# A change to a kernel

A Trainium2 kernel in Tile for eight cores. Each change is traced through the code before it is run; then its result is given, and at the end why.

## The reference

~~~python
import numpy as np
import jax
import jax.numpy as jnp
def _softmax(x, axis=-1):
    return jax.nn.softmax(x, axis=axis)
def _gelu(x):
    return jax.nn.gelu(x, approximate=True)
def _silu(x):
    return jax.nn.silu(x)
def _sigmoid(x):
    return jax.nn.sigmoid(x)
def _layernorm(x, axis=-1, eps=1e-05):
    m = jnp.mean(x, axis=axis, keepdims=True)
    v = jnp.var(x, axis=axis, keepdims=True)
    return (x - m) / jnp.sqrt(v + eps)
def _scatter_add(tgt, idx, src, axis=0):
    return tgt.at[idx].add(src)
def _segment_sum(src, seg, n):
    return jax.ops.segment_sum(src, seg, n)
kernel_name = 'mk_adaln_d1_jaxref_r4_f0587b'
def setup_float32(seed: int=0):
    np.random.seed(seed)
    _w = jnp.asarray
    def _L0_attn_setup():
        import jax, jax.numpy as jnp
        import numpy as np
        B, S, E, H, P = (2, 512, 256, 16, 512)
        HD = E // H
        key = jax.random.key(0)
        ks = jax.random.split(key, 10)
        std = E ** (-0.5)
        x = jax.random.normal(ks[0], (B, S, E), jnp.float32)
        Wq = jax.random.normal(ks[1], (E, E), jnp.float32) * std
        Wk = jax.random.normal(ks[2], (E, E), jnp.float32) * std
        Wv = jax.random.normal(ks[3], (E, E), jnp.float32) * std
        Wo = jax.random.normal(ks[4], (E, E), jnp.float32) * std
        rel_key = jax.random.normal(ks[5], (P, HD), jnp.float32) * 0.02
        z = jnp.zeros((E,), jnp.float32)
        return {'x': x, 'Wq': Wq, 'bq': z, 'Wk': Wk, 'bk': z, 'Wv': Wv, 'bv': z, 'Wo': Wo, 'bo': z, 'rel_key': rel_key}
    _L0_attn_in = _L0_attn_setup()
    def _L0_ffn_setup():
        import jax, jax.numpy as jnp
        import numpy as np
        B, S, D, O, E, K = (2, 512, 256, 256, 8, 2)
        key = jax.random.key(0)
        ks = jax.random.split(key, 6)
        def w(k, shape, fan_in):
            return jax.random.normal(k, shape, jnp.float32) * fan_in ** (-0.5)
        return {'x': jax.random.normal(ks[0], (B, S, D), jnp.float32), 'gate_w': w(ks[1], (E, D), D), 'gate_b': jnp.zeros((E,), jnp.float32), 'w1': w(ks[2], (E, D, O), D), 'b1': jnp.zeros((E, O), jnp.float32), 'w2': w(ks[3], (E, O, O), O), 'b2': jnp.zeros((E, O), jnp.float32), 'w3': w(ks[4], (E, O, O), O), 'b3': jnp.zeros((E, O), jnp.float32)}
    _L0_ffn_in = _L0_ffn_setup()
    _L0_c = _w((lambda *s: np.random.randn(*s).astype(np.float32) * 0.05)(4, 256))
    _L0_wmod = _w((lambda *s: np.random.randn(*s).astype(np.float32) * 0.05)(256, 6 * 256) * 256 ** (-0.5))
    _d = {'L0_attn_x': _L0_attn_in['x'], 'L0_attn_Wq': _L0_attn_in['Wq'], 'L0_attn_bq': _L0_attn_in['bq'], 'L0_attn_Wk': _L0_attn_in['Wk'], 'L0_attn_bk': _L0_attn_in['bk'], 'L0_attn_Wv': _L0_attn_in['Wv'], 'L0_attn_bv': _L0_attn_in['bv'], 'L0_attn_Wo': _L0_attn_in['Wo'], 'L0_attn_bo': _L0_attn_in['bo'], 'L0_attn_rel_key': _L0_attn_in['rel_key'], 'L0_ffn_gate_w': _L0_ffn_in['gate_w'], 'L0_ffn_gate_b': _L0_ffn_in['gate_b'], 'L0_ffn_w1': _L0_ffn_in['w1'], 'L0_ffn_b1': _L0_ffn_in['b1'], 'L0_ffn_w2': _L0_ffn_in['w2'], 'L0_ffn_b2': _L0_ffn_in['b2'], 'L0_ffn_w3': _L0_ffn_in['w3'], 'L0_ffn_b3': _L0_ffn_in['b3'], 'L0_c': _L0_c, 'L0_wmod': _L0_wmod}
    _x0 = _d['L0_attn_x']
    _d['L0_attn_x'] = jax.random.normal(jax.random.fold_in(jax.random.key(0), 1), (4, 2048, 256), dtype=_x0.dtype)
    del _x0
    return _d
def reference_float32(L0_attn_x, L0_attn_Wq, L0_attn_bq, L0_attn_Wk, L0_attn_bk, L0_attn_Wv, L0_attn_bv, L0_attn_Wo, L0_attn_bo, L0_attn_rel_key, L0_ffn_gate_w, L0_ffn_gate_b, L0_ffn_w1, L0_ffn_b1, L0_ffn_w2, L0_ffn_b2, L0_ffn_w3, L0_ffn_b3, L0_c, L0_wmod):
    def _L0_attn_ref(x, Wq, bq, Wk, bk, Wv, bv, Wo, bo, rel_key):
        import jax, jax.numpy as jnp
        import numpy as np
        B, S, E, H, P = (2, 512, 256, 16, 512)
        HD = E // H
        b, s, e = x.shape
        p, hd = rel_key.shape
        h = e // hd
        scale = hd ** (-0.5)
        def split_heads(t):
            return t.reshape(b, s, h, hd).transpose(0, 2, 1, 3)
        q = split_heads(x @ Wq + bq)
        k = split_heads(x @ Wk + bk)
        v = split_heads(x @ Wv + bv)
        scores = jnp.einsum('bhid,bhjd->bhij', q, k)
        rel = jnp.einsum('bhid,pd->bhip', q, rel_key)
        i = jnp.arange(s)[:, None]
        j = jnp.arange(s)[None, :]
        rel_idx = jnp.clip(j - i + p - 1, 0, p - 1)
        bias = jnp.take_along_axis(rel, jnp.broadcast_to(rel_idx[None, None], (b, h, s, s)), axis=3)
        causal = j <= i
        logits = jnp.where(causal[None, None], (scores + bias) * scale, -jnp.inf)
        attn = jax.nn.softmax(logits, axis=-1)
        out = jnp.einsum('bhij,bhjd->bhid', attn, v)
        out = out.transpose(0, 2, 1, 3).reshape(b, s, e)
        return out @ Wo + bo
    def _L0_ffn_ref(x, gate_w, gate_b, w1, b1, w2, b2, w3, b3):
        import jax, jax.numpy as jnp
        import numpy as np
        B, S, D, O, E, K = (2, 512, 256, 256, 8, 2)
        probs = jax.nn.softmax(x @ gate_w.T + gate_b, axis=-1)
        _, topi = jax.lax.top_k(probs, K)
        onehot = jax.nn.one_hot(topi, E, dtype=probs.dtype)
        cw = jnp.einsum('bske,bsk->bse', onehot, probs[..., :K])
        out = jnp.zeros(x.shape[:2] + (O,), x.dtype)
        for e in range(E):
            h = jax.nn.relu(x @ w1[e] + b1[e])
            h = jax.nn.relu(h @ w2[e] + b2[e])
            h = h @ w3[e] + b3[e]
            out = out + cw[..., e:e + 1] * h
        return out
    x = L0_attn_x
    mod = (_silu(L0_c) @ L0_wmod).reshape(L0_c.shape[0], 6, 1, -1)
    sa, ca, ga, sb, cb, gb = (mod[:, 0], mod[:, 1], mod[:, 2], mod[:, 3], mod[:, 4], mod[:, 5])
    ga = (2 * (ga >= 0) - 1) * jnp.maximum(jnp.abs(ga), 0.25)
    gb = (2 * (gb >= 0) - 1) * jnp.maximum(jnp.abs(gb), 0.25)
    h = _layernorm(x, axis=-1) * (1 + ca) + sa
    x = x + ga * _L0_attn_ref(h, L0_attn_Wq, L0_attn_bq, L0_attn_Wk, L0_attn_bk, L0_attn_Wv, L0_attn_bv, L0_attn_Wo, L0_attn_bo, L0_attn_rel_key)
    h = _layernorm(x, axis=-1) * (1 + cb) + sb
    x = x + gb * _L0_ffn_ref(h, L0_ffn_gate_w, L0_ffn_gate_b, L0_ffn_w1, L0_ffn_b1, L0_ffn_w2, L0_ffn_b2, L0_ffn_w3, L0_ffn_b3)
    return x
_drawn_inputs = setup_float32
def setup_float32(seed=0):
    import zlib
    import numpy as np
    out = dict(_drawn_inputs(seed))
    spreads = {'L0_attn_bq': (0.0, 2.0),
     'L0_attn_bk': (0.0, 2.0),
     'L0_attn_bv': (0.0, 0.305),
     'L0_attn_bo': (0.0, 0.323),
     'L0_ffn_gate_b': (0.0, 0.611),
     'L0_ffn_b1': (0.0, 2.0),
     'L0_ffn_b2': (0.0, 2.0),
     'L0_ffn_b3': (0.0, 0.8)}
    factors = {'L0_attn_rel_key': 53.731, 'L0_ffn_w1': 2.689}
    for name, (base, spread) in spreads.items():
        noise = np.random.default_rng([zlib.crc32(name.encode()), seed]).standard_normal(out[name].shape)
        drawn = base * np.exp(spread * noise) if base else spread * noise
        out[name] = jnp.asarray(drawn.astype(out[name].dtype))
    for name, factor in factors.items():
        out[name] = (out[name] * factor).astype(out[name].dtype)
    return out
def setup_inputs():
    return {k: jnp.asarray(v).astype(jnp.bfloat16) for k, v in setup_float32(0).items()}
def reference(**inputs):
    out = reference_float32(**{k: v.astype(jnp.float32) for k, v in inputs.items()})
    return jax.tree.map(lambda v: v.astype(jnp.bfloat16), out)
~~~

## The kernel

This version passes the check below.

~~~python
from collections import deque
import concourse.bass as bass
import concourse.tile as tile
from concourse import mybir
AF = mybir.ActivationFunctionType
ALU = mybir.AluOpType
BF = mybir.dt.bfloat16
F32 = mybir.dt.float32
U32 = mybir.dt.uint32
I32 = mybir.dt.int32
PSUM = bass.MemoryType.PSUM
NT = 8
EPS = 1e-5
BIG = 3.0e38
def input_shard_spec():
    b = ("core_a", "core_b")
    return {"L0_attn_x": (b, None, None), "L0_c": (b, None)}
def bc(ap, axis, n):
    a = ap.unsqueeze(axis)
    shape = list(a.shape)
    shape[axis] = n
    return a.to_broadcast(shape)
def kernel(tc, ins, outs):
    nc = tc.nc
    V, S, G, PE = nc.vector, nc.scalar, nc.gpsimd, nc.tensor
    x = ins["L0_attn_x"]
    out = outs[0]
    rho_sp = nc.sync.partition_id() % 2
    rho_pool = nc.gpsimd.partition_id() % 2
    rho_dve = nc.vector.partition_id() % 2
    from contextlib import ExitStack
    with ExitStack() as es:
        pool = lambda name, bufs, **k: es.enter_context(tc.tile_pool(name=name, bufs=bufs, **k))
        cst = pool("cst", 1)
        wk = pool("wk", 2)
        pn = pool("pn", 2)
        pf = pool("pf", 24)
        psS = pool("psS", 3, space=PSUM)
        psM = pool("psM", 2, space=PSUM)
        def ps(shape, dt=F32, name="m"):
            return psM.tile(shape, dt, name=name, tag="m")
        ev = [nc.dram_tensor(f"ev{t}", [128, 8, 256], BF) for t in range(NT)]
        cwd = [nc.dram_tensor(f"cwd{t}", [8, 128], BF) for t in range(NT)]
        es.enter_context(tc.manual_schedule(engines={PE.engine, S.engine, V.engine, G.engine}))
        xn = {}
        def load_x(t):
            a = wk.tile([128, 2, 256], BF, name="xn", tag="xn", bufs=3)
            nc.sync.dma_start(out=a[:], in_=x[0, 256 * t:256 * t + 256, :].rearrange("(b p) f -> p b f", p=128))
            xn[t] = a
        def load(nm, shape, src, pl=cst, eng=nc.sync, **kw):
            a = pl.tile(shape, BF, name=nm, **kw)
            eng.dma_start(out=a[:], in_=src)
            return a
        load_x(0)
        cT = load("cT", [128, 2], ins["L0_c"][0, :].rearrange("(k p) -> p k", p=128), eng=nc.scalar)
        wm_src = ins["L0_wmod"][:, :].rearrange("(k p) o -> p k o", p=128)
        wmc = [load("wmod0", [128, 2, 512], wm_src[:, :, 0:512], pf, nc.scalar, tag="F")]
        rk = ins["L0_attn_rel_key"]
        rkt = load("rkt", [128, 4, 16], rk[:, :].rearrange("(b p) d -> p b d", p=128))
        R0 = load("R0", [128, 16], rk[0:1, :].to_broadcast([128, 16]))
        wsrc = lambda nm: ins["L0_attn_" + nm][:, :].rearrange("(k p) o -> p k o", p=128)
        Wk = load("Wk", [128, 2, 256], wsrc("Wk"))
        Wq = load("Wq", [128, 2, 256], wsrc("Wq"), eng=nc.scalar)
        bqT = load("bqT", [128, 2], ins["L0_attn_bq"][:].rearrange("(j p) -> p j", p=128), eng=nc.scalar)
        Wv = load("Wv", [128, 2, 256], wsrc("Wv"))
        load_x(1)
        NB = 34
        stk = cst.tile([NB, 128], BF, name="stk")
        nc.sync.dma_start(out=stk[0:16, :], in_=ins["L0_ffn_b1"][:, :].rearrange("e (k p) -> (e k) p", p=128))
        nc.sync.dma_start(out=stk[16:32, :], in_=ins["L0_ffn_b2"][:, :].rearrange("e (k p) -> (e k) p", p=128))
        nc.sync.dma_start(out=stk[32:34, :], in_=ins["L0_attn_bv"][:].rearrange("(k p) -> k p", p=128))
        for i in (1, 2):
            wmc.append(load(f"wmod{i}", [128, 2, 512], wm_src[:, :, 512 * i:512 * i + 512], pf, tag="F"))
        Wo = load("Wo", [128, 2, 256], wsrc("Wo"))
        bo = load("bo", [128, 256], ins["L0_attn_bo"][None, :].to_broadcast([128, 256]))
        xo = cst.tile([128, NT, 256], BF, name="xo")
        nc.sync.dma_start(
            out=xo[:].unsqueeze(2),
            in_=x[0].rearrange("(t n two) f -> n t two f", two=2, t=NT)[:, :, bass.ds(rho_sp, 1), :])
        load_x(2)
        gw = load("gw", [8, 256], ins["L0_ffn_gate_w"][:, :])
        gb8 = load("gb8", [128, 8], ins["L0_ffn_gate_b"][None, :].to_broadcast([128, 8]))
        W = {}
        for i in (1, 2, 3):
            W[i] = cst.tile([128, 8, 2, 256], BF, name=f"w{i}")
            for e in range(0, 8, 2):
                nc.sync.dma_start(out=W[i][:, e:e + 2],
                                  in_=ins[f"L0_ffn_w{i}"][e:e + 2].rearrange("e (k p) o -> p e k o", p=128))
        b3 = load("b3", [8, 256], ins["L0_ffn_b3"][:, :])
        def wmod(k, lo, n):
            assert lo % 512 + n <= 512
            return wmc[lo // 512][:, k, lo % 512:lo % 512 + n]
        idf = cst.tile([128, 128], F32, name="idf")
        V.memset(idf[:], 1.0)
        G.affine_select(out=idf[:], in_=idf[:], pattern=[[-1, 128]], compare_op=ALU.is_equal, fill=0.0,
                        base=0, channel_multiplier=1)
        idb = cst.tile([128, 128], BF, name="idb")
        G.tensor_copy(idb[:], idf[:])
        mhalf = cst.tile([128, 2], F32, name="mhalf")
        V.memset(mhalf[:], -0.5)
        ii = cst.tile([128, 1], I32, name="ii")
        G.iota(ii[:], pattern=[[0, 1]], base=0, channel_multiplier=1)
        i2 = cst.tile([128, 1], I32, name="i2")
        V.tensor_scalar(i2[:], ii[:], 4, 1, ALU.logical_shift_right, ALU.bitwise_and)
        par = cst.tile([128, 2], F32, name="par")
        for c in range(2):
            V.tensor_scalar(par[:, c:c + 1], i2[:], c, None, ALU.is_equal)
        RTp = cst.tile([128, 832], BF, name="RTp")
        V.memset(RTp[:, 0:160], 0.0)
        V.memset(RTp[:, 672:832], 0.0)
        sel8 = cst.tile([128, 8, 8, 16], BF, name="sel8")
        G.tensor_copy(sel8[:], bc(idb[:].rearrange("p (i d) -> p i d", d=16), 2, 8))
        i3 = cst.tile([128, 1], I32, name="i3")
        V.tensor_scalar(i3[:], ii[:], 4, None, ALU.logical_shift_right)
        i4 = cst.tile([128, 16, 8], I32, name="i4")
        G.iota(i4[:], pattern=[[0, 16], [1, 8]], base=0, channel_multiplier=0)
        mask8 = cst.tile([128, 128], BF, name="mask8")
        V.tensor_tensor(mask8[:], i3[:].to_broadcast([128, 128]), i4[:].rearrange("p a b -> p (a b)"), ALU.is_equal)
        def late_early():
            W0 = cst.tile([128, 130], F32, name="W0")
            G.memset(W0[:], 1.0)
            G.affine_select(out=W0[:], in_=W0[:], pattern=[[1, 130]], compare_op=ALU.is_ge, fill=0.0,
                            base=0, channel_multiplier=-1)
            G.tensor_copy(msk[:], W0[:, bass.ds(rho_pool, 64, 2)])
            for b0, b1 in ((0, 2), (2, 16)):
                G.memset(Vh[:, b0:b1, :, 16:17], 1.0)
                G.memset(Vh[:, b0:b1, 16, 0:16], 0.0)
            G.iota(iota8[:], pattern=[[1, 8]], base=0, channel_multiplier=0, allow_small_or_imprecise_dtypes=True)
        msk = cst.tile([128, 64], BF, name="msk")
        Kt = cst.tile([128, 2, 2048], BF, name="Kt")
        Vt = cst.tile([128, 16, 17 * 17], BF, name="Vt")
        Vh = Vt[:].rearrange("p b (h d) -> p b h d", d=17)
        iota8 = cst.tile([128, 8], F32, name="iota8")
        silb = cst.tile([128, 2], BF, name="silb")
        mA = cst.tile([128, 4], F32, name="mA")
        T = cst.tile([128, 768], BF, name="T")
        QZ, B8 = {}, {}
        def modmm(p, lo, n):
            for m in range(n):
                for k in range(2):
                    PE.matmul(p[:, m:m + 1], wmod(k, lo + 128 * m, 128), silb[:, k:k + 1],
                              start=(k == 0), stop=(k == 1))
        def ln(srcs, dst, t0=False):
            nb = len(srcs)
            mv = wk.tile([128, nb, 2], F32, name="mv", tag="mv", bufs=3)
            for b in range(nb):
                st = wk.tile([128, 6], F32, name="st", tag="st", bufs=4)
                V.bn_stats(st[:], srcs[b])
                V.bn_aggr(mv[:, b, :], st[:])
            ve = wk.tile([128, nb], F32, name="ve", tag="ve", bufs=3)
            rs = wk.tile([128, nb], F32, name="rs", tag="rs", bufs=3)
            G.tensor_scalar(ve[:], mv[:, :, 1], EPS, None, ALU.add)
            G.tensor_tensor(rs[:], ve[:], mhalf[:, 0:nb], ALU.pow)
            def fin():
                for b in range(nb):
                    V.tensor_scalar(dst[b], srcs[b], mv[:, b, 0:1], rs[:, b:b + 1], ALU.subtract, ALU.mult)
            return fin
        def proj_tasks(t):
            st = {}
            first = t == 0
            def a():
                if t + 2 < NT and t > 0:
                    load_x(t + 2)
                xh = wk.tile([128, 2, 256], BF, name="xh", tag="xh")
                st["fin"] = ln([xn[t][:, b, :] for b in range(2)], [xh[:, b, :] for b in range(2)])
                st["xh"] = xh
            def a2():
                st["fin"]()
            def b():
                xh = st["xh"]
                p = ps([128, 2, 2, 128], BF, name="pxT")
                for k in range(2):
                    for b in range(2):
                        PE.transpose(p[:, k, b, :], xh[:, b, 128 * k:128 * k + 128], idb[:])
                hT = wk.tile([128, 2, 256], BF, name="hT", tag="hT")
                for k in range(2):
                    src = p[:, k].rearrange("p b n -> p (b n)")
                    if first and k == 1:
                        S.activation(hT[:, k, :], src, AF.Identity, bias=mA[:, k:k + 1], scale=mA[:, 2 + k:3 + k])
                    else:
                        V.tensor_scalar(hT[:, k, :], src, mA[:, 2 + k:3 + k], mA[:, k:k + 1], ALU.mult, ALU.add)
                hq = wk.tile([128, 2, 128], BF, name="hq", tag="hq")
                V.tensor_copy(hq[:], hT[:, :, bass.ds(rho_dve, 128, 2)])
                st["hT"], st["hq"] = hT, hq
            def kk():
                hT = st["hT"]
                p = ps([128, 2, 256], name="pK")
                for j in range(2):
                    for k in range(2):
                        PE.matmul(p[:, j, :], Wk[:, k, 128 * j:128 * j + 128], hT[:, k, :],
                                  start=(k == 0), stop=(k == 1))
                if first:
                    S.copy(Kt[:, :, 256 * t:256 * t + 256], p[:])
                else:
                    V.tensor_copy(Kt[:, :, 256 * t:256 * t + 256], p[:])
            def q():
                hq = st["hq"]
                p = ps([128, 2, 128], name="pQ")
                for j in range(2):
                    for k in range(2):
                        PE.matmul(p[:, j, :], Wq[:, k, 128 * j:128 * j + 128], hq[:, k, :], start=(k == 0), stop=(k == 1))
                Q = wk.tile([128, 2, 128], BF, name="Q", tag="Q")
                V.tensor_tensor(Q[:], p[:], bc(bqT[:], 2, 128), ALU.add)
                st["Q"] = Q
                QZ[t] = wk.tile([128, 2, 2, 128], BF, name="QZ", tag="QZ")
                for c in range(2):
                    V.tensor_scalar(QZ[t][:, c], Q[:], par[:, c:c + 1], None, ALU.mult)
            def s8(r):
                def f():
                    if r == 0:
                        B8[t] = wk.tile([128, 4, 2, 2, 128], BF, name="B8", tag="B8")
                    p = ps([128, 2, 256], name="pS8")
                    for c in range(2):
                        PE.matmul(p[:, c, :], sel8[:, 2 * r + c].rearrange("p a d -> p (a d)"),
                                  st["Q"][:].rearrange("p j n -> p (j n)"), start=True, stop=True)
                    V.tensor_tensor(B8[t][:, r].rearrange("p c j n -> p (c j) n"),
                                    p[:].rearrange("p c (j n) -> p (c j) n", j=2), bc(mask8[:], 1, 4), ALU.mult)
                return f
            def v():
                hT = st["hT"]
                p = ps([128, 2, 256], name="pV")
                for b in range(2):
                    for k in range(2):
                        PE.matmul(p[:, b, :], hT[:, k, 128 * b:128 * b + 128], Wv[:, k, :],
                                  start=(k == 0), stop=(k == 1))
                V.tensor_copy(Vh[:, 2 * t:2 * t + 2, 0:16, 0:16], p[:].rearrange("p b (h d) -> p b h d", h=16))
            return [(a, 0.0), (a2, 0.0), (b, 0.3), (q, .25)], [(kk, .45), (s8(0), .23), (s8(1), .23), (v, .45), (s8(2), .23), (s8(3), .23)]
        PN, PF = {}, {}
        def steps(t):
            nn = min(5, 2 * t + 1)
            out = [("far", kb) for kb in range(2 * t - 4)]
            out.append(("half", nn))
            return out + [("near", d) for d in range(nn - 1, -1, -1)]
        def scores(t, kind, i):
            s = [psS.tile([128, 2, 4, 128], F32, name="s", tag="s") for _ in range(2)]
            if kind == "far":
                ops = [(i, slice(0, 128), slice(0, 128))]
            else:
                ops = [(2 * t + u - i, slice(64 * u, 64 * u + 64), slice(64 - 64 * u, 128 - 64 * u))
                       for u in ([1] if kind == "half" else [1, 0])]
            bias = kind == "near" or (kind == "half" and i <= 4)
            for j in range(2):
                for kb, qs, os in ops:
                    for r in range(4):
                        PE.matmul(s[r // 2][:, r % 2].rearrange("p (c j) n -> p c j n", c=2)[:, :, j, os],
                                  Kt[32 * r:32 * r + 32, j, 128 * kb:128 * kb + 128],
                                  QZ[t][32 * r:32 * r + 32, :, j, qs],
                                  start=(j == 0 and kb == ops[0][0]), stop=not bias, tile_position=(32 * r, 0),
                                  skip_group_check=True)
            if bias:
                for a in range(8):
                    w0 = 640 - 16 * a - 128 * i
                    for r in range(4):
                        o = s[r // 2][:, r % 2].rearrange("p m (u n) -> p m u n", u=2)
                        b = B8[t][:, r].rearrange("p c j (u n) -> p (c j) u n", u=2)
                        for u in ([1] if kind == "half" else [None]):
                            if u is None:
                                PE.matmul(o[:, :, :, 8 * a:8 * a + 8], T[:, w0:w0 + 128], b[:, :, ::-1, 8 * a:8 * a + 8],
                                          start=False, stop=True, skip_group_check=True)
                            else:
                                PE.matmul(o[:, :, 0, 8 * a:8 * a + 8], T[:, w0:w0 + 128], b[:, :, 1, 8 * a:8 * a + 8],
                                          start=False, stop=True, skip_group_check=True)
            for X in range(2):
                if kind == "far":
                    pt = pf.tile([128, 8, 128], BF, name="F", tag="F")
                    PF.setdefault((t, i), []).append(pt)
                    S.activation(pt[:].rearrange("p a n -> p (a n)"), s[X][:].rearrange("p r m n -> p (r m n)"),
                                 AF.Exp, scale=0.25)
                    continue
                if (t, X) not in PN:
                    PN[t, X] = pn.tile([128, 8, 6 * 128], BF, name="N", tag="N")
                dst = PN[t, X]
                src = s[X][:].rearrange("p r m n -> p (r m) n")
                if kind == "half":
                    S.activation(dst[:, :, 128 * i + 64:128 * i + 128], src[:, :, 0:64], AF.Exp, scale=0.25)
                else:
                    S.activation(dst[:, :, 128 * i + 64:128 * i + 192], src, AF.Exp, scale=0.25)
                    if i == 0:
                        v = dst[:, :, 64:192].rearrange("p a (u n) -> p a u n", u=2)
                        V.tensor_tensor(v, v, bc(bc(msk[:], 1, 2), 1, 8), ALU.mult)
        OT = {}
        def pv_tasks(t):
            def f(m):
                def g():
                    c, j = m // 2, m % 2
                    if m == 0:
                        OT[t] = wk.tile([128, 4, 128], BF, name="OT", tag="OT")
                    o = ps([128, 128], name="pO")
                    top = 2 * t + 1
                    for kb in range(top + 1):
                        far = kb < 2 * t - 4
                        qs = slice(64, 128) if kb == top else slice(0, 128)
                        for r in range(4):
                            h = 8 * j + 2 * r + c
                            if far:
                                mov = PF[t, kb][r // 2][:, 4 * (r % 2) + m, :]
                            else:
                                sl = top - kb
                                mov = PN[t, r // 2][:, 4 * (r % 2) + m, 128 * sl + qs.start:128 * sl + 128]
                            PE.matmul(o[32 * r:32 * r + 32, qs], Vt[:, kb, 17 * h:17 * h + 32], mov,
                                      start=(kb == 0), stop=(kb >= top - 1), tile_position=(0, 32 * r),
                                      skip_group_check=True)
                    V.tensor_copy(OT[t][:, m, :], o[:])
                return g
            return [(f(m), .2 + .06 * (2 * t + 2)) for m in range(4)]
        D = {}
        def late_consts():
            def a():
                p = ps([128, NB], BF, name="pst")
                PE.transpose(p[:], stk[:], idb[0:NB, 0:NB])
                bT = cst.tile([128, NB], BF, name="bT")
                V.tensor_copy(bT[:], p[:])
                D["bT"] = bT
                p = ps([128, 4], name="pmB")
                modmm(p, 768, 4)
                mB = cst.tile([128, 4], F32, name="mB")
                V.tensor_copy(mB[:, 0:2], p[:, 0:2])
                V.tensor_scalar(mB[:, 2:4], p[:, 2:4], 1.0, None, ALU.add)
                D["mB"] = mB
            def gate(nm, lo):
                def f():
                    p = ps([128, 256], name="pg")
                    for k in range(2):
                        PE.matmul(p[:], silb[:, k:k + 1].to_broadcast([128, 128]), wmod(k, lo, 256),
                                  start=(k == 0), stop=(k == 1))
                    s = wk.tile([128, 256], F32, name="gs", tag="gs", bufs=1)
                    V.tensor_scalar(s[:], p[:], 0.0, None, ALU.is_ge)
                    g = cst.tile([128, 256], F32, name=nm)
                    V.scalar_tensor_tensor(g[:], p[:], 0.25, s[:], ALU.max, ALU.mult)
                    V.tensor_scalar(s[:], p[:], 0.0, None, ALU.is_lt)
                    a = wk.tile([128, 256], F32, name="gabs", tag="gabs", bufs=1)
                    V.scalar_tensor_tensor(a[:], p[:], -0.25, s[:], ALU.min, ALU.mult)
                    G.tensor_tensor(g[:], g[:], a[:], ALU.add)
                    D[nm] = g
                return f
            def b():
                bT = D["bT"]
                p = ps([128, 256], name="pbo")
                for k in range(2):
                    PE.matmul(p[:], bT[:, 32 + k:33 + k].to_broadcast([128, 128]), Wo[:, k, :],
                              start=(k == 0), stop=(k == 1))
                s = wk.tile([128, 256], F32, name="bos", tag="gs", bufs=1)
                V.tensor_tensor(s[:], p[:], bo[:], ALU.add)
                D["gbo"] = cst.tile([128, 256], F32, name="gbo")
                V.tensor_tensor(D["gbo"][:], s[:], D["ga"][:], ALU.mult)
                p = ps([128, 2, 8], BF, name="pgw")
                for k in range(2):
                    PE.transpose(p[:, k, :], gw[:, 128 * k:128 * k + 128], idb[0:8, 0:8])
                D["gwT"] = cst.tile([128, 2, 8], F32, name="gwT")
                V.tensor_copy(D["gwT"][:], p[:])
            return [(a, .6), (gate("ga", 512), .3), (b, .4), (gate("gb", 1280), .3)]
        def late_moe():
            def a():
                bT = D["bT"]
                nb1 = cst.tile([128, 8, 2], BF, name="nb1")
                V.tensor_scalar(nb1[:].rearrange("p e k -> p (e k)"), bT[:, 0:16], -1.0, None, ALU.mult)
                D["nb1"] = nb1
                p = ps([128, 8, 2], name="pb2")
                for e in range(8):
                    for m in range(2):
                        for k in range(2):
                            PE.matmul(p[:, e, m:m + 1], W[2][:, e, k, 128 * m:128 * m + 128],
                                      bT[:, 2 * e + k:2 * e + k + 1], start=(k == 0), stop=(k == 1))
                b2p = cst.tile([128, 8, 2], F32, name="b2p")
                V.tensor_tensor(b2p[:].rearrange("p e m -> p (e m)"), p[:].rearrange("p e m -> p (e m)"),
                                bT[:, 16:32], ALU.add)
                nb2 = cst.tile([128, 8, 2], F32, name="nb2")
                V.tensor_scalar(nb2[:], b2p[:], -1.0, None, ALU.mult)
                D["nb2"] = nb2
                ZB = cst.tile([128, 8, 2, 8], BF, name="ZB")
                G.memset(ZB[:], 0.0)
                for e in range(8):
                    G.tensor_copy(ZB[:, e, :, e], b2p[:, e, :])
                D["ZB"] = ZB
            def b():
                p = ps([8, 256], name="pb3")
                for e in range(8):
                    for k in range(2):
                        PE.matmul(p[:], D["ZB"][:, e, k, :], W[3][:, e, k, :],
                                  start=(e == 0 and k == 0), stop=(e == 7 and k == 1))
                b3p = cst.tile([8, 256], BF, name="b3p")
                V.tensor_tensor(b3p[:], p[:], b3[:], ALU.add)
                D["b3p"] = b3p
            return [(a, 1.8), (b, 1.7)]
        X2, H2, CWB, CWT = {}, {}, {}, {}
        def post_tasks(t):
            st = {}
            def a():
                p = ps([128, 2, 2, 4, 32], BF, name="pOt")
                for m in range(4):
                    PE.transpose(p[:, m // 2, m % 2].rearrange("p r c -> p (r c)"), OT[t][:, m, :], idb[:])
                rl = wk.tile([128, 2, 2, 4], F32, name="rl", tag="rl")
                V.reciprocal(rl[:].rearrange("p c j r -> p (c j) r"), p[:, :, :, :, 16].rearrange("p c j r -> p (c j) r"))
                at = wk.tile([128, 2, 4, 2, 16], BF, name="at", tag="at")
                for j in range(2):
                    V.tensor_tensor(at[:, j].rearrange("p r c d -> p c r d"), p[:, :, j, :, 0:16],
                                    bc(rl[:, :, j], 3, 16), ALU.mult)
                st["at"] = at
                xb = wk.tile([128, 256], F32, name="xb", tag="xb")
                G.tensor_tensor(xb[:], xo[:, t, :], D["gbo"][:], ALU.add)
                st["xb"] = xb
            def b():
                af = st["at"][:].rearrange("p j r c d -> p (j r c d)")
                p = ps([128, 2, 128], BF, name="paT")
                for k in range(2):
                    PE.transpose(p[:, k, :], af[:, 128 * k:128 * k + 128], idb[:])
                aT = wk.tile([128, 2, 128], BF, name="aT", tag="aT")
                V.tensor_copy(aT[:], p[:])
                st["aT"] = aT
            def c():
                p = ps([128, 256], name="pWo")
                for k in range(2):
                    PE.matmul(p[:], st["aT"][:, k, :], Wo[:, k, :], start=(k == 0), stop=(k == 1))
                tmp = wk.tile([128, 256], F32, name="tmp", tag="tmp", bufs=1)
                V.tensor_tensor(tmp[:], p[:], D["ga"][:], ALU.mult)
                X2[t] = wk.tile([128, 256], F32, name="x2", tag="x2", bufs=6)
                V.tensor_tensor(X2[t][:], tmp[:], st["xb"][:], ALU.add)
                xh = wk.tile([128, 256], F32, name="xh2", tag="xh2")
                st["fin"] = ln([X2[t][:]], [xh[:]])
                st["xh"] = xh
            def c2():
                st["fin"]()
            def d():
                p = ps([128, 2, 128], name="ph2")
                for k in range(2):
                    PE.transpose(p[:, k, :], st["xh"][:, 128 * k:128 * k + 128], idf[:])
                h32 = wk.tile([128, 2, 128], F32, name="h32", tag="h32")
                for k in range(2):
                    V.tensor_scalar(h32[:, k, :], p[:, k, :], D["mB"][:, 2 + k:3 + k], D["mB"][:, k:k + 1],
                                    ALU.mult, ALU.add)
                g0, n, _ = grp[t]
                if t == g0:
                    H2[g0] = wk.tile([128, 2, 256], BF, name="h2T", tag="h2T", bufs=3)
                G.tensor_copy(H2[g0][:, :, 128 * (t - g0):128 * (t - g0) + 128], h32[:])
                st["h32"] = h32
            def e():
                p = ps([128, 8], name="pgate")
                for k in range(2):
                    PE.matmul(p[:], st["h32"][:, k, :], D["gwT"][:, k, :], start=(k == 0), stop=(k == 1))
                lg = wk.tile([128, 8], F32, name="lg", tag="lg")
                V.tensor_tensor(lg[:], p[:], gb8[:], ALU.add)
                mx = wk.tile([128, 8], F32, name="mx", tag="mx")
                V.max(mx[:], lg[:])
                nm = wk.tile([128, 1], F32, name="nm", tag="nm")
                V.tensor_scalar(nm[:], mx[:, 0:1], -1.0, None, ALU.mult)
                ix = wk.tile([128, 8], U32, name="ix", tag="ix")
                V.max_index(ix[:], mx[:], lg[:])
                ixf = wk.tile([128, 2], F32, name="ixf", tag="ixf")
                V.tensor_copy(ixf[:], ix[:, 0:2])
                ex = wk.tile([128, 8], F32, name="ex", tag="ex")
                sm = wk.tile([128, 1], F32, name="sm", tag="sm")
                S.activation(ex[:], lg[:], AF.Exp, bias=nm[:], accum_out=sm[:])
                st.update(ex=ex, sm=sm, ixf=ixf)
            def e2():
                ex, sm, ixf = st["ex"], st["sm"], st["ixf"]
                rc = wk.tile([128, 1], F32, name="rc", tag="rc")
                V.reciprocal(rc[:], sm[:])
                pr = wk.tile([128, 2], F32, name="pr", tag="pr")
                V.tensor_scalar(pr[:], ex[:, 0:2], rc[:], None, ALU.mult)
                c1 = wk.tile([128, 8], F32, name="c1", tag="c1")
                V.tensor_scalar(c1[:], iota8[:], ixf[:, 0:1], pr[:, 0:1], ALU.is_equal, ALU.mult)
                c2 = wk.tile([128, 8], F32, name="c2", tag="c2")
                V.tensor_scalar(c2[:], iota8[:], ixf[:, 1:2], pr[:, 1:2], ALU.is_equal, ALU.mult)
                cw = wk.tile([128, 8], BF, name="cw", tag="cw")
                V.tensor_tensor(cw[:], c1[:], c2[:], ALU.add)
                st["cw"] = cw
            def f():
                p = ps([8, 128], BF, name="pcw")
                PE.transpose(p[:], st["cw"][:], idb[:])
                CWT[t] = wk.tile([8, 128], BF, name="cwT", tag="cwT", bufs=8)
                V.tensor_copy(CWT[t][:], p[:])
                g0, n, _ = grp[t]
                if t == g0:
                    CWB[g0] = wk.tile([128, 8, 256], BF, name="cwb", tag="cwb", bufs=2)
                nc.sync.dma_start(out=cwd[t][:, :], in_=CWT[t][:])
                nc.sync.dma_start(out=CWB[g0][:, :, 128 * (t - g0):128 * (t - g0) + 128],
                                  in_=cwd[t][:, :].unsqueeze(0).to_broadcast([128, 8, 128]))
            return [(a, .4), (b, .2), (c, .3), (c2, 0.), (d, .5), (e, .2), (e2, 0.), (f, .1)]
        grp = {}
        for g0, n in ((0, 2), (2, 2), (4, 2), (6, 1), (7, 1)):
            for t in range(g0, g0 + n):
                grp[t] = (g0, n, 2 // n)
        def moe_tasks(t0):
            _, n, ne = grp[t0]
            nt = 128 * n
            h1, h2 = {}, {}
            def layer(i, e0, src):
                p = ps([128, ne, 2, nt], name=f"pl{i}")
                for ee in range(ne):
                    for m in range(2):
                        for k in range(2):
                            PE.matmul(p[:, ee, m, :], W[i][:, e0 + ee, k, 128 * m:128 * m + 128], src(ee, k),
                                      start=(k == 0), stop=(k == 1))
                return p[:].rearrange("p e m n -> p (e m) n")
            def relu(dst, p, nb, e0):
                V.tensor_tensor(dst[:].rearrange("p e m n -> p (e m) n"), p,
                                bc(nb[:, e0:e0 + ne, :].rearrange("p e m -> p (e m)"), 2, nt), ALU.max)
            def l1(e0):
                def f():
                    p = layer(1, e0, lambda ee, k: H2[t0][:, k, 0:nt])
                    h1[e0] = wk.tile([128, ne, 2, nt], BF, name="h1", tag="h1", bufs=4)
                    relu(h1[e0], p, D["nb1"], e0)
                return f
            def l2(e0):
                def f():
                    p = layer(2, e0, lambda ee, k: h1[e0][:, ee, k, :])
                    hh = wk.tile([128, ne, 2, nt], BF, name="hh", tag="hh", bufs=2)
                    relu(hh, p, D["nb2"], e0)
                    h2[e0] = wk.tile([128, ne, 2, nt], BF, name="h2", tag="h2", bufs=9)
                    G.tensor_tensor(h2[e0][:], hh[:], bc(CWB[t0][:, e0:e0 + ne, 0:nt], 2, 2), ALU.mult)
                return f
            st = {}
            def l3(t, part):
                ts = slice(128 * (t - t0), 128 * (t - t0) + 128)
                def f():
                    if part == 0:
                        st[t] = ps([128, 256], name="pl3")
                    p = st[t]
                    for e in range(4 * part, 4 * part + 4):
                        for k in range(2):
                            PE.matmul(p[:], h2[e // ne * ne][:, e % ne, k, ts], W[3][:, e, k, :],
                                      start=(e == 0 and k == 0), stop=False)
                    if part == 0:
                        return
                    PE.matmul(p[:], CWT[t][:], D["b3p"][:], start=False, stop=True)
                    y = wk.tile([128, 256], F32, name="y", tag="y", bufs=1)
                    V.tensor_tensor(y[:], p[:], D["gb"][:], ALU.mult)
                    mine = wk.tile([128, 256], BF, name="mine", tag="mine")
                    V.tensor_tensor(mine[:], y[:], X2[t][:], ALU.add)
                    st["mine", t] = mine
                return f
            def send(t):
                def f():
                    inc = cc.remote_dma_broadcast_einops(ev[t][:, :, :], st["mine", t][:], remote_sem=cc.sems[t],
                                                         repeat="R p f -> S p R f")
                    cc.wait_inc(cc.sems[t], inc, acquire=[ev[t][:, :, :]])
                    nc.sync.dma_start(
                        out=out[:, 256 * t:256 * t + 256, :].rearrange("b (p r) f -> p b r f", r=2),
                        in_=ev[t][:, :, :].rearrange("p (b r) f -> p b r f", r=2))
                return f
            C = .46
            E = list(range(0, 8, ne))
            q = [(l1(E[0]), C), (l1(E[1]), C)]
            for i in range(2, len(E)):
                q += [(l1(E[i]), C), (l2(E[i - 2]), C)]
            q += [(l2(E[-2]), C), (l2(E[-1]), C)]
            for t in range(t0, t0 + n):
                q += [(l3(t, 0), .9), (l3(t, 1), .95), (send(t), 0.)]
            return q
        th = cst.tile([128, 2], F32, name="th")
        S.activation(th[:], cT[:], AF.Tanh, scale=0.5)
        sil = cst.tile([128, 2], F32, name="sil")
        pr0, pr1 = proj_tasks(0), proj_tasks(1)
        pr0, qr0 = pr0
        pr1, qr1 = pr1
        pr0[0][0]()
        V.tensor_scalar(sil[:], th[:], 1.0, 0.5, ALU.add, ALU.mult)
        V.tensor_tensor(silb[:], sil[:], cT[:], ALU.mult)
        pr0[1][0]()
        p = ps([128, 4], name="pmA")
        modmm(p, 0, 4)
        V.tensor_copy(mA[:, 0:2], p[:, 0:2])
        V.tensor_scalar(mA[:, 2:4], p[:, 2:4], 1.0, None, ALU.add)
        NTd = wk.tile([128, 4, 8, 16], BF, name="NTd", tag="NTd", bufs=1)
        V.tensor_tensor(NTd[:], bc(rkt[:], 2, 8), bc(bc(R0[:], 1, 8), 1, 4), ALU.subtract)
        p = ps([128, 4, 128], BF, name="pT")
        for b in range(4):
            PE.transpose(p[:, b, :], NTd[:, b].rearrange("p a d -> p (a d)"), idb[:])
        S.copy(RTp[:, 160:672], p[:].rearrange("p b n -> p (b n)"))
        for c in range(8):
            nc.sync.dma_start(out=T[16 * c:16 * c + 16, :],
                              in_=RTp[16 * c:16 * c + 16, bass.ds(31 - 2 * c - rho_sp, 768)])
        pr0[2][0]()
        pr0[3][0]()
        qr0[0][0]()
        for i in (1, 2, 4, 5):
            qr0[i][0]()
        pr1[0][0]()
        late_early()
        cc = es.enter_context(tc.collective(replica_groups=[list(range(8))], shared_outs=[ev[t][:, :, :] for t in range(NT)], sems=NT))
        moe, pv, post, proj, proj2, late = deque(), deque(), deque(), deque(), deque(), deque()
        proj2.append(qr0[3])
        proj.extend(pr1[1:])
        pend2 = qr1
        SLOT = 2.0
        for t in range(NT):
            todo = steps(t)
            nfar = max(0, 2 * t - 4)
            if t > 0:
                pv.extend(pv_tasks(t - 1))
                post.extend(post_tasks(t - 1))
                if t > 1:
                    proj2.extend(pend2)
                    pend2 = []
                if t + 1 < NT:
                    a, b = proj_tasks(t + 1)
                    proj.extend(a)
                    if t > 1:
                        pend2 = b
                    else:
                        proj.extend(b)
            else:
                proj.extend(pend2)
                pend2 = []
            if t == 1:
                late.extend(late_consts())
            if t == 2:
                late.extend(late_moe())
            def run(q):
                f, c = q.popleft()
                f()
                used[0] += c
            for i, (kind, arg) in enumerate(todo):
                used = [0.0]
                if kind != "far":
                    while pv:
                        run(pv)
                if kind == "near" or (kind == "half" and arg <= 4):
                    while proj2 and t > 0:
                        run(proj2)
                scores(t, kind, arg)
                left = len(todo) - i
                budget = SLOT - {"far": .35, "half": .35, "near": 1.4}[kind]
                for _ in range(-(-len(proj2) // max(1, nfar + 1 - i))):
                    run(proj2)
                if pv:
                    run(pv)
                    while pv and used[0] + pv[0][1] < budget:
                        run(pv)
                for _ in range(-(-len(proj) // left)):
                    run(proj)
                if post and not pv and not (late and t == 1):
                    run(post)
                    if len(post) > left:
                        run(post)
                if late:
                    run(late)
                while moe and used[0] + .5 * moe[0][1] < budget:
                    run(moe)
                    if post and not pv and used[0] < budget and len(post) > left:
                        run(post)
            for q in (proj, pv, late, post):
                while q:
                    run(q)
            if t > 0 and grp[t - 1][0] + grp[t - 1][1] == t:
                moe.extend(moe_tasks(grp[t - 1][0]))
        pv.extend(pv_tasks(NT - 1))
        post.extend(post_tasks(NT - 1))
        while pv:
            pv.popleft()[0]()
        while post or moe:
            if post:
                post.popleft()[0]()
            for _ in range(2):
                if moe:
                    moe.popleft()[0]()
        for f, _ in moe_tasks(NT - 1):
            f()
~~~

## The check

Each version is built for the chip and then run in the instruction-level simulator with its race detector on. The run must end, and the outputs must be finite and agree with the reference within bounds. A version can fail by a data race, a semaphore race, a deadlock, NaN or inf, wrong values, a read of memory that it has not written, or a refusal by the build. The simulator fills memory that was never written with NaN and refuses most reads of bytes that still belong to an earlier tile. Tile gives a tile its slot at its first write; tiles of one tag take their slots in the order in which the code first writes them, while other ready work may be reordered; a deadlock over slots is found when the kernel is built.

## Change 1, to the kernel above

~~~diff
--- before.py
+++ after.py
@@ -63,33 +63,34 @@
         Wq = load("Wq", [128, 2, 256], wsrc("Wq"), eng=nc.scalar)
         bqT = load("bqT", [128, 2], ins["L0_attn_bq"][:].rearrange("(j p) -> p j", p=128), eng=nc.scalar)
         Wv = load("Wv", [128, 2, 256], wsrc("Wv"))
-        load_x(1)
         NB = 34
-        stk = cst.tile([NB, 128], BF, name="stk")
-        nc.sync.dma_start(out=stk[0:16, :], in_=ins["L0_ffn_b1"][:, :].rearrange("e (k p) -> (e k) p", p=128))
-        nc.sync.dma_start(out=stk[16:32, :], in_=ins["L0_ffn_b2"][:, :].rearrange("e (k p) -> (e k) p", p=128))
-        nc.sync.dma_start(out=stk[32:34, :], in_=ins["L0_attn_bv"][:].rearrange("(k p) -> k p", p=128))
-        for i in (1, 2):
-            wmc.append(load(f"wmod{i}", [128, 2, 512], wm_src[:, :, 512 * i:512 * i + 512], pf, tag="F"))
-        Wo = load("Wo", [128, 2, 256], wsrc("Wo"))
-        bo = load("bo", [128, 256], ins["L0_attn_bo"][None, :].to_broadcast([128, 256]))
-        xo = cst.tile([128, NT, 256], BF, name="xo")
-        nc.sync.dma_start(
-            out=xo[:].unsqueeze(2),
-            in_=x[0].rearrange("(t n two) f -> n t two f", two=2, t=NT)[:, :, bass.ds(rho_sp, 1), :])
-        load_x(2)
-        gw = load("gw", [8, 256], ins["L0_ffn_gate_w"][:, :])
-        gb8 = load("gb8", [128, 8], ins["L0_ffn_gate_b"][None, :].to_broadcast([128, 8]))
-        W = {}
-        for i in (1, 2, 3):
-            W[i] = cst.tile([128, 8, 2, 256], BF, name=f"w{i}")
-            for e in range(0, 8, 2):
-                nc.sync.dma_start(out=W[i][:, e:e + 2],
-                                  in_=ins[f"L0_ffn_w{i}"][e:e + 2].rearrange("e (k p) o -> p e k o", p=128))
-        b3 = load("b3", [8, 256], ins["L0_ffn_b3"][:, :])
         def wmod(k, lo, n):
             assert lo % 512 + n <= 512
             return wmc[lo // 512][:, k, lo % 512:lo % 512 + n]
+        L, W = {}, {}
+        def bulk_loads():
+            load_x(1)
+            stk = L['stk'] = cst.tile([NB, 128], BF, name="stk")
+            nc.sync.dma_start(out=stk[0:16, :], in_=ins["L0_ffn_b1"][:, :].rearrange("e (k p) -> (e k) p", p=128))
+            nc.sync.dma_start(out=stk[16:32, :], in_=ins["L0_ffn_b2"][:, :].rearrange("e (k p) -> (e k) p", p=128))
+            nc.sync.dma_start(out=stk[32:34, :], in_=ins["L0_attn_bv"][:].rearrange("(k p) -> k p", p=128))
+            for i in (1, 2):
+                wmc.append(load(f"wmod{i}", [128, 2, 512], wm_src[:, :, 512 * i:512 * i + 512], pf, tag="F"))
+            Wo = L['Wo'] = load("Wo", [128, 2, 256], wsrc("Wo"))
+            bo = L['bo'] = load("bo", [128, 256], ins["L0_attn_bo"][None, :].to_broadcast([128, 256]))
+            xo = L['xo'] = cst.tile([128, NT, 256], BF, name="xo")
+            nc.sync.dma_start(
+                out=xo[:].unsqueeze(2),
+                in_=x[0].rearrange("(t n two) f -> n t two f", two=2, t=NT)[:, :, bass.ds(rho_sp, 1), :])
+            load_x(2)
+            gw = L['gw'] = load("gw", [8, 256], ins["L0_ffn_gate_w"][:, :])
+            gb8 = L['gb8'] = load("gb8", [128, 8], ins["L0_ffn_gate_b"][None, :].to_broadcast([128, 8]))
+            for i in (1, 2, 3):
+                W[i] = cst.tile([128, 8, 2, 256], BF, name=f"w{i}")
+                for e in range(0, 8, 2):
+                    nc.sync.dma_start(out=W[i][:, e:e + 2],
+                                      in_=ins[f"L0_ffn_w{i}"][e:e + 2].rearrange("e (k p) o -> p e k o", p=128))
+            b3 = L['b3'] = load("b3", [8, 256], ins["L0_ffn_b3"][:, :])
         idf = cst.tile([128, 128], F32, name="idf")
         V.memset(idf[:], 1.0)
         G.affine_select(out=idf[:], in_=idf[:], pattern=[[-1, 128]], compare_op=ALU.is_equal, fill=0.0,
@@ -226,6 +227,7 @@
                 V.tensor_copy(Vh[:, 2 * t:2 * t + 2, 0:16, 0:16], p[:].rearrange("p b (h d) -> p b h d", h=16))
             return [(a, 0.0), (a2, 0.0), (b, 0.3), (q, .25)], [(kk, .45), (s8(0), .23), (s8(1), .23), (v, .45), (s8(2), .23), (s8(3), .23)]
         PN, PF = {}, {}
+        deferred = []
         def steps(t):
             nn = min(5, 2 * t + 1)
             out = [("far", kb) for kb in range(2 * t - 4)]
@@ -248,9 +250,9 @@
                                   start=(j == 0 and kb == ops[0][0]), stop=not bias, tile_position=(32 * r, 0),
                                   skip_group_check=True)
             if bias:
-                for a in range(8):
+                for a, r in [(a, 2 * X + r) for X in range(2) for a in range(8) for r in range(2)]:
                     w0 = 640 - 16 * a - 128 * i
-                    for r in range(4):
+                    if True:
                         o = s[r // 2][:, r % 2].rearrange("p m (u n) -> p m u n", u=2)
                         b = B8[t][:, r].rearrange("p c j (u n) -> p (c j) u n", u=2)
                         for u in ([1] if kind == "half" else [None]):
@@ -277,7 +279,7 @@
                     S.activation(dst[:, :, 128 * i + 64:128 * i + 192], src, AF.Exp, scale=0.25)
                     if i == 0:
                         v = dst[:, :, 64:192].rearrange("p a (u n) -> p a u n", u=2)
-                        V.tensor_tensor(v, v, bc(bc(msk[:], 1, 2), 1, 8), ALU.mult)
+                        deferred.append(lambda v=v: V.tensor_tensor(v, v, bc(bc(msk[:], 1, 2), 1, 8), ALU.mult))
         OT = {}
         def pv_tasks(t):
             def f(m):
@@ -447,6 +449,9 @@
                 V.max_index(ix[:], mx[:], lg[:])
                 ixf = wk.tile([128, 2], F32, name="ixf", tag="ixf")
                 V.tensor_copy(ixf[:], ix[:, 0:2])
+                st.update(lg=lg, nm=nm, ixf=ixf)
+            def e1():
+                lg, nm, ixf = st["lg"], st["nm"], st["ixf"]
                 ex = wk.tile([128, 8], F32, name="ex", tag="ex")
                 sm = wk.tile([128, 1], F32, name="sm", tag="sm")
                 S.activation(ex[:], lg[:], AF.Exp, bias=nm[:], accum_out=sm[:])
@@ -475,7 +480,10 @@
                 nc.sync.dma_start(out=cwd[t][:, :], in_=CWT[t][:])
                 nc.sync.dma_start(out=CWB[g0][:, :, 128 * (t - g0):128 * (t - g0) + 128],
                                   in_=cwd[t][:, :].unsqueeze(0).to_broadcast([128, 8, 128]))
-            return [(a, .4), (b, .2), (c, .3), (c2, 0.), (d, .5), (e, .2), (e2, 0.), (f, .1)]
+            def g():
+                if grp[t][0] + grp[t][1] == t + 1:
+                    moe.extend(moe_tasks(grp[t][0]))
+            return [(a, .4), (b, .2), (c, .3), (c2, 0.), (d, .5), (e, .2), (e1, 0.), (e2, 0.), (f, .1), (g, 0.)]
         grp = {}
         for g0, n in ((0, 2), (2, 2), (4, 2), (6, 1), (7, 1)):
             for t in range(g0, g0 + n):
@@ -575,6 +583,8 @@
         qr0[0][0]()
         for i in (1, 2, 4, 5):
             qr0[i][0]()
+        bulk_loads()
+        stk, Wo, bo, xo, gw, gb8, b3 = (L[n] for n in ('stk', 'Wo', 'bo', 'xo', 'gw', 'gb8', 'b3'))
         pr1[0][0]()
         late_early()
         cc = es.enter_context(tc.collective(replica_groups=[list(range(8))], shared_outs=[ev[t][:, :, :] for t in range(NT)], sems=NT))
@@ -612,18 +622,24 @@
                 used[0] += c
             for i, (kind, arg) in enumerate(todo):
                 used = [0.0]
-                if kind != "far":
+                if kind != "far" and pv:
+                    for f in deferred:
+                        f()
+                    deferred.clear()
                     while pv:
                         run(pv)
                 if kind == "near" or (kind == "half" and arg <= 4):
                     while proj2 and t > 0:
                         run(proj2)
+                late_ops, deferred[:] = deferred[:], []
                 scores(t, kind, arg)
+                for f in late_ops:
+                    f()
                 left = len(todo) - i
-                budget = SLOT - {"far": .35, "half": .35, "near": 1.4}[kind]
+                budget = SLOT - {"far": .35, "half": .35, "near": 1.2}[kind]
                 for _ in range(-(-len(proj2) // max(1, nfar + 1 - i))):
                     run(proj2)
-                if pv:
+                if pv and i > 0:
                     run(pv)
                     while pv and used[0] + pv[0][1] < budget:
                         run(pv)
@@ -639,11 +655,11 @@
                     run(moe)
                     if post and not pv and used[0] < budget and len(post) > left:
                         run(post)
-            for q in (proj, pv, late, post):
+            for q in (proj, late):
                 while q:
                     run(q)
-            if t > 0 and grp[t - 1][0] + grp[t - 1][1] == t:
-                moe.extend(moe_tasks(grp[t - 1][0]))
+        for f in deferred:
+            f()
         pv.extend(pv_tasks(NT - 1))
         post.extend(post_tasks(NT - 1))
         while pv:
@@ -654,5 +670,3 @@
             for _ in range(2):
                 if moe:
                     moe.popleft()[0]()
-        for f, _ in moe_tasks(NT - 1):
-            f()
~~~

### Trace

1. Hunks in diff order.
 - Loads of `xn[1]`, `stk`, `wmod1/2`, `Wo`, `bo`, `xo`, `xn[2]`, `gw`, `gb8`, `W`, `b3` move into `bulk_loads()`. Names go through `L`; `W` is a dict made earlier.
 - New list `deferred`.
 - The bias loop in `scores` is reordered: all of `s[0]`, then all of `s[1]`.
 - The `msk` multiply on `PN` becomes a deferred lambda.
 - `e` is split into `e` and `e1`; a new task `g` extends `moe`.
 - `bulk_loads()` is called before `pr1[0][0]()`.
 - The main loop changes: deferred flush, `pv` only at `i > 0`, near budget .8, and `pv`/`post` no longer drained at the end of `t`.
 - The final `moe_tasks(NT - 1)` loop is removed.

2. Is anything read before `bulk_loads()`? Before the call run `pr0` a, a2, b, q, `modmm(p, 0, 4)`, the `T` DMAs and `qr0` 0, 1, 2, 4, 5. `modmm` reads `wmod(k, 0..384, 128)`, which is `wmc[0]`, still loaded early. `a` of block 0 reads `xn[0]` and skips `load_x(t + 2)` since `t > 0` is false. `Wk`, `Wq`, `bqT`, `Wv`, `rkt`, `R0` stay early. The unpacking from `L` then gives the outer closures `stk`, `Wo`, `bo`, `xo`, `gw`, `gb8`, `b3` their values before any late or post task runs. `pr1[0][0]()` needs `xn[1]`, and issues `load_x(3)` as the fourth `xn` tile in 3 slots; `xn[0]`'s last reader, `pr0[1]`, is already issued. Order 0, 1, 2, 3 holds. The `T` DMAs ahead on sync wait on `RTp`, which needs none of the moved loads.

3. Does the bias reorder drop or repeat a matmul? The list gives r = 0,1 for eight values of `a`, then r = 2,3 for eight: 32 pairs, each once. `w0` is recomputed per pair. Each `s[r // 2][:, r % 2]` is 4*128 fp32, one 2 KiB bank; the only `start=True` remains at j=0 of the first `kb`, ahead of these on the in-order PE. Nothing is lost.

4. Can `pv` read `PN[t]` unmasked? The lambda binds `v=v`, one per X, appended only at near 0, the last step of `t`. For t=0 the next step is t=1 half: `kind != "far" and pv` holds, so `deferred` runs before `run(pv)`. t=1 to t=2 is the same. For t=3 the next step is far 0: `late_ops, deferred[:] = deferred[:], []` saves both, `scores` runs, then `late_ops` run, and `pv` starts only at `i > 0`. For t=7 `for f in deferred` precedes the last `pv`. The mask is traced before its readers each time, so Tile orders them. The next `PN` tiles (2 slots) are first written at the half step, after `while pv`. Other near steps write columns 192 and above, disjoint from 64:192.

5. Does `i > 0` overfill the 24 `F` slots? At t=7, `pv(6)` holds 8 far blocks, 16 tiles, and each of the four `m` tasks reads all of them. Cost is .2+.06*14 = 1.04 against 1.65, so one task per far step: i=1,2,3,4. Scores at i=0..3 bring 18, 20, 22, 24. At i=4 tile 25 is needed by `S.activation` before `m`=3 is traced. Is that a cycle? S waits on the release, which waits on PE's `m`=3. PE before it has only `scores(7, "far", 4)` and `s8`. Those matmuls need `psS` slots freed by activations of i=3, which have slots 23 and 24. `s8` and `m`=3 need `psM`, freed by V copies that use no result of the blocked activation. No post runs while `pv` is non-empty. PE therefore reaches `m`=3 and S resumes: a stall, not a cycle. At t=6 the need is 12 tiles plus 2 per step, 22 at i=4, so it fits.

6. With `post` undrained, which slots can block? Counts follow. t=1: `late` is non-empty at each of 4 steps, so 10 post tasks remain. t=2: 20 tasks, 2 per step over 6 steps, leaving 8 of post(1). `OT[2]` at t=3 needs `OT[0]`, read by post a(0) at t=2 i=0; free.

7. t=3: 18 tasks; post starts at i=2 and `g(1)` at i=5 extends `moe` with 22 tasks, after `f(1)`. `nb1`, `nb2`, `ZB`, `b3p` came from t=2. About 3 moe tasks run; 5 tasks of post(2) stay. t=4: 15 post tasks and roughly 12 moe tasks; only `g(3)` remains. `OT[3]` at t=4 needs `OT[1]`, read at t=2 i=5. `OT[4]` at t=5 needs `OT[2]`, read at t=3. Both hold.

8. t=5: the last 7 tasks of moe(0) finish by about i=6; `g(3)` queues moe(2). `d(4)` takes the third `h2T` slot; `f(4)` reuses the `cwb` slot of group 0, whose `l2` tasks were finished at i=0. t=6: moe(2) ends about i=7, `c(5)` takes the sixth `x2`.

9. t=7: `g(5)` at i=4 queues moe(4). `c(6)`, about i=7, needs `X2[0]`, freed by moe(0); `d(6)` needs `H2[0]`, freed; `f(6)` needs `CWB[2]`, freed at t=6. `g(6)` comes near i=14. Tail: `c(7)` needs `X2[1]`, `d(7)` needs `H2[2]`, `f(7)` needs `CWB[4]`, whose `l2` tasks ended about i=10 of t=7. All are ahead in program order with margin, so V and G do not block on their own later work. `cwT` has 8 slots for 8 tiles.

10. Are all groups still sent? `g(t)` fires for t = 1, 3, 5, 6, 7. `g(7)` is in the tail's `while post or moe`, which goes on until `moe` is empty, so the removed final loop is replaced and all eight `send` calls are made once.

11. `e`/`e1`: `lg`, `nm`, `ixf` go through `st`; `e2` reads `ex`, `sm`, `ixf` set by `e1`. Post is FIFO, so two slots suffice. `l3(t,0)` holds one of two `psM` slots; each interposed task has one at a time and frees it by V. Open pairs never overlap, since `moe` is FIFO.

12. Weighing: no access found unordered, unwritten or cyclic. The riskiest is tile 25 of `F` at t=7 i=4, closed by PE reaching `m`=3 without S. Next is the deferred mask, closed by the flush of `deferred` or `late_ops` running before `run(pv)`. The forecast is a pass, with residual doubt over how the builder treats that slot wait.

Verdict before the run: it passes the check (chance of passing: 84 in 100).

### Result

The version passed the check.

## Why change 1 passed

A near version gave wrong values:

~~~text
AssertionError: relative error 2.856737e-02 > 2e-2
assert 0.028567370304352576 < 0.02
~~~

From that version to this one:

~~~diff
--- before.py
+++ after.py
@@ -623,5 +623,8 @@
             for i, (kind, arg) in enumerate(todo):
                 used = [0.0]
-                if kind != "far":
+                if kind != "far" and pv:
+                    for f in deferred:
+                        f()
+                    deferred.clear()
                     while pv:
                         run(pv)
~~~

The riskiest part is the causal mask. At `near` 0, `scores` no longer multiplies `msk` in place; it appends a lambda to `deferred`, while `pv_tasks` reads those `PN` columns. The multiply must therefore be issued before the first `run(pv)` of that tile.

At t = 3 to 7 the first step, the one after the previous tile's `near` 0, is `far`: `late_ops` runs after `scores`, and `if pv and i > 0` keeps `pv` out of step 0. At t = 1 and t = 2, `2 * t - 4` gives no far step, so the first step is `half` and `while pv` drains before `scores`. Only `for f in deferred: f()` ahead of that loop covers them. The last tile is covered by `for f in deferred` after the main loop.

The near version lacks that flush. Its `pv` for tiles 0 and 1 read unmasked exponentials, future keys included, in both the numerators and the denominators. The multiply followed as a `late_ops` entry, after its reader. Tile orders accesses as the code writes them, so this is neither a race nor NaN but finite error: `relative error 2.856737e-02 > 2e-2`. The message names no tile; that tiles 0 and 1 carry the error follows from the code. The rule comes from the code's issue order.

On a chip. No chip run of this version is shown, and a pass in the simulator leaves that open.

The trace in hindsight. Step 4 decided it: it walked t = 0 to 1 and t = 1 to 2 through the `half` step and closed them with the flush before `run(pv)`, exactly what the near version lacks. The recount agrees on 10 tasks in `post`, 22 in `moe(0)`, 16 `F` tiles held by `pv(6)`, and tile 25 at t=7, i=4. The pass settles step 12's doubt over that slot wait: the build found no deadlock. Step 12 ranked this slot above the mask, yet the near run shows the mask order as the fault one missing block brings. Steps 7 to 9 give some positions as "about"; no verdict rests on their exact values.

To carry over. When an in-place update is turned into a deferred call, check for every iteration, especially those whose early steps are absent (here t = 1 and 2, with no `far` step), that it is issued before the first reader.
